# A change to a kernel

A Trainium2 kernel in raw Bass. Each change is traced through the code before it is run; then its result is given, and at the end why.

## The inputs

From the reference program:

~~~python
kernel_name = 'mk_seq_preln_d1_jaxref_r8_355e80'
_drawn_inputs = setup_inputs
def setup_inputs(seed: int=0):
    np.random.seed(seed)
    _w = jnp.asarray
    def _L0_attn_setup():
        import jax, jax.numpy as jnp
        import numpy as np
        D_MODEL = 128
        N_HEADS = 16
        D_K = D_MODEL // N_HEADS
        IDX_HEADS = 4
        IDX_DIM = 64
        TOP_K = 64
        ROPE_BASE = 1250
        NEG_INF = -1e+30
        def _rope(x):
            b, s, h, d = x.shape
            inv_freq = 1.0 / ROPE_BASE ** (jnp.arange(0, d, 2, dtype=jnp.float32) / d)
            t = jnp.arange(s, dtype=jnp.float32)
            freqs = jnp.outer(t, inv_freq)
            cos = jnp.cos(freqs)[None, :, None, :]
            sin = jnp.sin(freqs)[None, :, None, :]
            x1, x2 = (x[..., ::2], x[..., 1::2])
            o1 = x1 * cos - x2 * sin
            o2 = x2 * cos + x1 * sin
            return jnp.stack([o1, o2], axis=-1).reshape(b, s, h, d).astype(x.dtype)
        key = jax.random.key(seed)
        ks = jax.random.split(key, 6)
        B, S, D = (2, 256, D_MODEL)
        sd = 1.0 / np.sqrt(D)
        return {'x': jax.random.normal(ks[0], (B, S, D), jnp.float32), 'qkv_w': jax.random.uniform(ks[1], (3 * D, D), jnp.float32, -sd, sd), 'wo_w': jax.random.uniform(ks[2], (D, D), jnp.float32, -sd, sd), 'iq_w': jax.random.uniform(ks[3], (IDX_HEADS * IDX_DIM, D), jnp.float32, -sd, sd), 'ik_w': jax.random.uniform(ks[4], (IDX_DIM, D), jnp.float32, -sd, sd), 'iw_w': jax.random.uniform(ks[5], (IDX_HEADS, D), jnp.float32, -sd, sd)}
    _L0_attn_in = _L0_attn_setup()
    def _L0_ffn_setup():
        import jax, jax.numpy as jnp
        import numpy as np
        N_EMBD = 128
        N_STATE = 512
        key = jax.random.key(seed)
        k_x, k_w1, k_b1, k_w2, k_b2 = jax.random.split(key, 5)
        x = jax.random.normal(k_x, (4, 256, N_EMBD), dtype=jnp.float32)
        w1 = jax.random.normal(k_w1, (N_EMBD, N_STATE), dtype=jnp.float32) * (1.0 / np.sqrt(N_EMBD))
        b1 = jax.random.normal(k_b1, (N_STATE,), dtype=jnp.float32) * 0.02
        w2 = jax.random.normal(k_w2, (N_STATE, N_EMBD), dtype=jnp.float32) * (1.0 / np.sqrt(N_STATE))
        b2 = jax.random.normal(k_b2, (N_EMBD,), dtype=jnp.float32) * 0.02
        return {'x': x, 'w1': w1, 'b1': b1, 'w2': w2, 'b2': b2}
    _L0_ffn_in = _L0_ffn_setup()
    _d = {'L0_attn_x': _L0_attn_in['x'], 'L0_attn_qkv_w': _L0_attn_in['qkv_w'], 'L0_attn_wo_w': _L0_attn_in['wo_w'], 'L0_attn_iq_w': _L0_attn_in['iq_w'], 'L0_attn_ik_w': _L0_attn_in['ik_w'], 'L0_attn_iw_w': _L0_attn_in['iw_w'], 'L0_ffn_w1': _L0_ffn_in['w1'], 'L0_ffn_b1': _L0_ffn_in['b1'], 'L0_ffn_w2': _L0_ffn_in['w2'], 'L0_ffn_b2': _L0_ffn_in['b2']}
    _x0 = _d['L0_attn_x']
    _d['L0_attn_x'] = jax.random.normal(jax.random.fold_in(jax.random.key(seed), 1), (4, 1024, 128), dtype=_x0.dtype)
    del _x0
    return _d
def setup_inputs(seed=0):
    import zlib
    import numpy as np
    out = dict(_drawn_inputs(seed))
    spreads = {}
    factors = {'L0_ffn_b1': 5.116, 'L0_ffn_b2': 3.331}
    for name, (base, spread) in spreads.items():
        noise = np.random.default_rng([zlib.crc32(name.encode()), seed]).standard_normal(out[name].shape)
        drawn = base * np.exp(spread * noise) if base else spread * noise
        out[name] = jnp.asarray(drawn.astype(out[name].dtype))
    for name, factor in factors.items():
        out[name] = (out[name] * factor).astype(out[name].dtype)
    return out
~~~

## The kernel

This version passes the check below. Parts that the changes do not touch are left out, as marked.

~~~python
from contextlib import ExitStack
import concourse.bass as bass
from concourse import mybir
F32 = mybir.dt.float32
BF16 = mybir.dt.bfloat16
ALU = mybir.AluOpType
ACT = mybir.ActivationFunctionType
AX = mybir.AxisListType
P = 128
BANK = 512
B, S, D = 4, 1024, 128
HEADS, DK = 16, 8
IH, ID = 4, 64
TOPK = 64
STATE = 512
HG, HL = 4, 4
TILES = S // P
GROUPS = S // BANK
PARTS = 3
KROWS = PARTS * PARTS * DK
KC = KROWS + PARTS
# ... lines 22 to 28 left out
STEPS = [(hg, g, j) for hg in range(HG) for g in range(GROUPS) for j in range(4 * g + 4)]
CHUNKS = [(i, c, min(BANK, P * (i + 1) - c), h)
          for i in range(TILES) for c in range(0, P * (i + 1), BANK) for h in range(IH)]
NSTEP, NCHUNK, NPAIR = len(STEPS), len(CHUNKS), 2 * len(STEPS)
assert NSTEP == NCHUNK == 48
NGRP = HG * GROUPS
HALF_CHUNKS = 16
GROUP_END = [k for k in range(NSTEP) if k + 1 == NSTEP or STEPS[k + 1][:2] != STEPS[k][:2]]
def span(k):
    _, g, j = STEPS[k]
    t0 = max(P * j, BANK * g)
    return t0, BANK * (g + 1) - t0
# ... lines 41 to 47 stand in the diff
COST_SUM = sum(PAIR_COST)
def windows(first, last):
    return [first + (last - first) * sum(PAIR_COST[:p]) / COST_SUM for p in range(PAIRS + 1)]
def chunk_times(start, lead):
    times = []
    for c, (i, _, _, _) in enumerate(CHUNKS):
        p = i // 2
        mine = [x for x, ch in enumerate(CHUNKS) if ch[0] // 2 == p]
# ... lines 56 to 61 stand in the diff
    start = windows(0.0, 0.93)
# ... lines 63 to 72 stand in the diff
        events.setdefault((p, min(ROUNDS, r)), []).append((what, n))
    return chunks_at, events
SLOTS = 4
FIRST = 2
def plan_first():
    slots = SLOTS * (GROUPS * B - FIRST)
    start = windows(0.10, 0.85)
    chunks_at = [[] for _ in range(slots)]
    for c, aim in enumerate(chunk_times(start, 0.0)):
# ... lines 82 to 88 left out
CHUNKS_AT, EVENTS = plan_batch()
FIRST_CHUNKS, FIRST_ROUNDS = plan_first()
QK_DMAS = 3 + 5
INDEX_DMAS = 6 + 4
class Chain:
    def __init__(self, eng, sem):
        self.eng, self.sem, self.count = eng, sem, 0
# ... lines 96 to 98 left out
    def wait(self, behind=0):
        if self.count > behind:
            self.eng.wait_ge(self.sem, self.count - behind)
# ... lines 102 to 104 left out
    def step(self):
        self.count += 1
        self.eng.sem_inc(self.sem, 1)
        self.wait()
    def restart(self):
        self.count = 0
        self.eng.sem_clear(self.sem)
class Selection:
    def __init__(self, nc, ctx, iw_all):
        def sb(name, shape, dt):
            return ctx.enter_context(nc.sbuf_tensor(name, shape, dt))
        def sem(name):
            return ctx.enter_context(nc.semaphore(name))
# ... lines 118 to 125 left out
        self.hidden = sb("hidden", [P, TILES, S], BF16)
        self.dots_ps = ctx.enter_context(nc.psum_tensor("dots_ps", [P, 2, BANK], F32))
        self.s_iqk = [sem(f"index_operands_loaded{r}") for r in range(2)]
        self.s_dots = sem("dots_ready")
        self.s_relu = sem("relu_ready")
        self.s_relu_used = sem("relu_used")
        self.s_index = sem("index_ready")
        self.s_sel = sem("selected")
    def load(self, sp, t, b):
        for half in range(2):
            n = BANK * (half + 1)
            for combo, pair in enumerate(((0, 0), (1, 1), (0, 2))):
                for lo, part in enumerate(pair):
                    src = t["iq_parts"][b, part, :, :, BANK * half:BANK * (half + 1)]
                    sp.dma_start(self.iq_op[ID * lo:ID * lo + ID, half, combo],
                                 src.rearrange("h d t -> d h t")).then_inc(self.s_iqk[half], 16)
# ... lines 142 to 145 left out
    def dots(self, pe, n, c):
        i, c0, wd, h = CHUNKS[c]
        half = i // 4
        if c == 0:
            pe.wait_ge(self.s_iqk[0], 16 * INDEX_DMAS * n + 16 * INDEX_DMAS)
        if c == HALF_CHUNKS:
            pe.wait_ge(self.s_iqk[1], 16 * INDEX_DMAS * n + 16 * INDEX_DMAS)
        if c >= 2 or not isinstance(n, int):
            pe.wait_ge(self.s_relu, NCHUNK * n + c - 1)
        qc = slice(P * (i % 4), P * (i % 4) + P)
        for m, kc in enumerate((0, 0, 1)):
            last = self.nc.tensor.matmul(self.dots_ps[:, c % 2, 0:wd], self.iq_op[:, half, m, h, qc],
                                         self.ik_op[:, half, kc, c0:c0 + wd], start=(m == 0), stop=(m == 2))
        last.then_inc(self.s_dots, 1)
    def keep_positive(self, act, n, c):
        i, c0, wd, h = CHUNKS[c]
        act.wait_ge(self.s_dots, NCHUNK * n + c + 1)
        if c >= 4 or not isinstance(n, int):
            act.wait_ge(self.s_relu_used, NCHUNK * n + c - 3)
        self.nc.scalar.activation(self.relu[:, c % 4, 0:wd], self.dots_ps[:, c % 2, 0:wd],
                                  ACT.Relu).then_inc(self.s_relu, 1)
# ... lines 167 to 169 left out
    def combine(self, pool, chain, n, c):
        nc = self.nc
        i, c0, wd, h = CHUNKS[c]
        dst = self.index[:, i % RING, c0:c0 + wd]
        weight = self.iw_cur[:, i, h:h + 1]
        if h == 0 and c0 == 0 and (i >= RING or not isinstance(n, int)):
            pool.wait_ge(self.s_sel, TILES * n + i - RING + 1)
        pool.wait_ge(self.s_relu, NCHUNK * n + c + 1)
# ... lines 178 to 181 left out
        else:
            chain.link(nc.gpsimd.tensor_scalar(r, r, weight, 0.0, ALU.mult, ALU.add))
            pool.wait_ge(self.s_relu_used, NCHUNK * n + c)
# ... lines 185 to 222 left out
def project_and_select_first(nc, t, ident, identb, sel, v_all, iw_all, q_op, k_op, bound, s_init, s_qk):
    with ExitStack() as ctx:
        def sb(name, shape, dt):
            return ctx.enter_context(nc.sbuf_tensor(name, shape, dt))
# ... lines 227 to 422 left out
            def turned(n):
                if n >= 2:
                    act.wait_ge(s_mm, NPROD * (n - 1))
                act.wait_ge(s_t, n + 1)
                nc.scalar.copy(xT[:, n % 2], ps[:, 0]).then_inc(s_xT, 1)
# ... lines 428 to 475 left out
        def _(pool):
# ... lines 477 to 499 left out
            nc.gpsimd.memset(q_op[64:KC, 1], 0.0).then_inc(s_init, 1)
# ... lines 501 to 524 left out
        def _(pe):
# ... lines 526 to 529 left out
            def turn(n):
# ... lines 531 to 533 left out
                for j in range(NT):
                    last = nc.tensor.transpose(ps[:, 0, P * j:P * (j + 1)], xn[:, j], ident[:])
                last.then_inc(s_t, 1)
# ... lines 537 to 542 left out
            for n in range(NA):
# ... lines 544 to 559 left out
                for e in range(2):
                    for j in range(2):
                        tile = 2 * e + j
                        last = nc.tensor.matmul(ps[:, 1 + e, (P + IH) * j:(P + IH) * (j + 1)],
                                                xT[:, n % 2, P * tile:P * (tile + 1)],
                                                w[:, COL["v"]:COL["v"] + P + IH], start=True, stop=True)
                    last.then_inc(s_mm, 1)
                pe.wait_ge(s_rc, 2 * n + 2)
                pe.wait_ge(s_sq, 2 * n + 2)
                for m in range(2 * NT):
                    last = nc.tensor.matmul(ps[:, 3, HEADS * m:HEADS * (m + 1)],
                                            squares[:, m // NT, P * (m % NT):P * (m % NT + 1)], head_of[:],
                                            start=True, stop=True)
                last.then_inc(s_nm, 1)
# ... lines 574 to 581 left out
            for a in range(2):
                last = nc.tensor.transpose(ps[0:HEADS, 1, P * a:P * (a + 1)], peak2[:, a], ident[:])
            last.then_inc(s_pt, 1)
            pe.wait_ge(s_pk, 2)
            nc.tensor.matmul(ps[0:1, 2, 0:HEADS], peak_product[:], ident[0:HEADS, 0:HEADS], start=True,
                             stop=True).then_inc(s_hb, 1)
def attend_all(nc, t, ident, identb, sel, v_all, q_op, k_op, bound, s_qk, ffn):
    with ExitStack() as ctx:
        def sb(name, shape, dt):
# ... lines 591 to 596 stand in the diff
        probs = sb("probs", [P, PB, HL, BANK], F32)
# ... lines 598 to 613 stand in the diff
        s_hid = [sem("hidden_t_even_ready"), sem("hidden_t_odd_ready")]
        s_v = sem("values_placed")
        s_sc = sem("logits_ready")
        s_p = sem("probs_ready")
        s_pv = sem("pv_done")
        s_mask = sem("weights_masked")
        s_oc = sem("out_copied")
        s_ot = sem("out_turned")
        s_norm = sem("normalised")
        s_ms = sem("max_logits_ready")
        s_mt = sem("max_taken")
        s_mtop = sem("maxima_ready")
        s_mturn = sem("maxima_turned")
        s_neg = sem("neg_parts_ready")
        s_cl = sem("max_rows_loaded")
        s_st = sem("rows_stored")
        s_chv = sem("vector_chain")
        s_chp = sem("pool_chain")
# ... lines 632 to 658 stand in the diff
                    if hg == 2 and index:
                        next_index(b + 2)
            with sp.Fori(0, B - 2) as b:
                batch(b, True, True)
            batch(B - 2, True, False)
            ffn.load_weights(sp, t)
            sp.wait_ge(s_st, 16)
            for half in range(2):
                ffn.load_rows(sp, t, 0, half)
            batch(B - 1, False, False)
# ... lines 669 to 693 stand in the diff
                        nc.tensor.matmul(bank, q_op[0:KROWS, r, hl, P * i:P * (i + 1)],
                                         k_op[0:KROWS, r, hl, c0:c0 + wd], start=True, stop=False,
                                         skip_group_check=True)
                        for j in range(c0 // P, (c0 + wd) // P):
                            last = nc.tensor.matmul(bank[:, P * j - c0:P * j - c0 + P],
                                                    hidden_t[:, j, P * i:P * (i + 1)], identb[:],
# ... lines 700 to 712 stand in the diff
                    for e in range(2):
                        if 2 * p + e < hidden_heads:
                            nc.tensor.matmul(pair[:, e, 0:wd], identb[:], hidden_t[:, j, t0:t0 + wd],
                                             start=True, stop=False)
                    for e in range(2):
                        last = nc.tensor.matmul(pair[:, e, 0:wd], k_op[:, r, 2 * p + e, P * j:P * (j + 1)],
                                                q_op[:, r, 2 * p + e, t0:t0 + wd],
                                                start=(2 * p + e >= hidden_heads), stop=True)
                    last.then_inc(s_sc, 1)
            def weigh(b, k, masked=False):
                hg, g, j = STEPS[k]
                t0, wd = span(k)
                n = GROUPS * hg + g
                if k == 0:
                    pe.wait_ge(s_v, b + 1)
                if j == 0 and not (isinstance(b, int) and b == 0 and n == 0):
# ... lines 729 to 797 stand in the diff
                last_batch(B - 1, False)
        @block.scalar
        def _(act):
            def exponents(b, k, banks=2):
                t0, wd = span(k)
                act.wait_ge(s_pv, NSTEP * b + max(k - PB + 1, 0))
                for p in range(2):
                    act.wait_ge(s_sc, NPAIR * b + 2 * k + p + 1)
                    nc.scalar.activation(probs[:, k % PB, 2 * p:2 * p + 2, 0:wd],
                                         pair_banks[(2 * k + p) % banks][:, :, 0:wd],
                                         ACT.Exp, scale=LOGIT_SCALE).then_inc(s_p, 1)
            def copy_out(b, n):
# ... lines 810 to 842 stand in the diff
        def _(pool):
            chain = Chain(pool, s_chp)
            chain.link(nc.gpsimd.memset(v_op[:, :, :, DK:VW], 0.0))
            nc.gpsimd.memset(v_op[:, :, :, DK:DK + 1], 1.0).then_inc(s_fill, 1)
            pool.wait_ge(s_fill, 1)
            def place_values(b):
                pool.wait_ge(s_pv, NSTEP * b)
                nc.gpsimd.tensor_copy(v_op[:, :, :, 0:DK],
                                      v_all[:, bass.ds(TILES * b, TILES), :].rearrange("p j (h d) -> p j h d", h=HEADS)
                                      ).then_inc(s_v, 1)
            def store(b):
                pool.wait_ge(s_norm, NGRP * b + NGRP)
                pool.dma_start(t["rows"][b], rows_out[:]).then_inc(s_st, 16)
            with pool.Fori(0, B - 1) as b:
                place_values(b)
                sel.begin_combine(chain, b + 1)
                for c in range(NCHUNK):
                    sel.combine(pool, chain, b + 1, c)
                store(b)
            place_values(B - 1)
            store(B - 1)
        @block.vector
        def _(dve):
# ... lines 866 to 894 stand in the diff
                exact_chain.link(nc.vector.tensor_copy(neg_parts[:, 1], neg[:, 1]))
                nc.vector.tensor_tensor(neg_parts[:, 2], neg[:, 1], neg_parts[:, 1],
                                        ALU.subtract).then_inc(s_neg, 1)
            def normalise(b, n):
                hg, g = n // GROUPS, n % GROUPS
                dve.wait_ge(s_ot, NGRP * b + n + 1)
                if n == 0 and not (isinstance(b, int) and b == 0):
                    dve.wait_ge(s_st, 16 * b)
                src = ps_t[:].rearrange("p (c h v) -> p c h v", c=4, h=HL)
                chain.link(nc.vector.reciprocal(recip[:], src[:, :, :, DK]))
# ... lines 905 to 943 stand in the diff
FFN_DMAS = 5
class FinishInputs:
    def __init__(self, nc, ctx):
        def sb(name, shape):
            return ctx.enter_context(nc.sbuf_tensor(name, shape, F32))
# ... lines 949 to 958 left out
    def load_rows(self, sp, t, b, half):
        rows = t["rows"][b, :, self.NT * half:self.NT * (half + 1)]
        sp.dma_start(self.orow[:, half], rows).then_inc(self.s_x[half], 16)
        sp.dma_start(self.xs[:, half], t["x"][b, half]).then_inc(self.s_x[half], 16)
    def load_weights(self, sp, t):
        for dst, name in ((self.wo, "wo"), (self.w1, "w1"), (self.b1, "b1"), (self.w2, "w2"), (self.b2, "b2")):
            sp.dma_start(dst[:], t[name]).then_inc(self.s_w, 16)
def finish_all(nc, t, ident, ffn):
    with ExitStack() as ctx:
        def sb(name, shape, dt):
            return ctx.enter_context(nc.sbuf_tensor(name, shape, dt))
        def sem(name):
            return ctx.enter_context(nc.semaphore(name))
# ... lines 972 to 985 left out
        ps = ctx.enter_context(nc.psum_tensor("psf", [P, 8, BANK], F32))
# ... lines 987 to 989 left out
        s_x2 = sem("x2_ready")
# ... lines 991 to 998 left out
        s_y = sem("ffn_products")
        s_res = sem("result_ready")
        s_st = sem("result_stored")
        s_ch = sem("vector_chain_f")
# ... lines 1003 to 1019 stand in the diff
            def turn_attn(b, half):
                n = 2 * b + half
                pe.wait_ge(s_x[half], 32 * b + 32)
                pe.wait_ge(s_oT, n)
                for j in range(NT):
                    last = nc.tensor.transpose(ps[:, 0, P * j:P * (j + 1)], orow[:, half, j], ident[:])
                last.then_inc(s_ot, 1)
            def project(n):
                pe.wait_ge(s_x2, n)
                pe.wait_ge(s_oT, n + 1)
                for j in range(NT):
                    last = nc.tensor.matmul(ps[:, 1, P * j:P * (j + 1)], oT[:, P * j:P * (j + 1)], wo[:],
                                            start=True, stop=True)
                last.then_inc(s_pr, 1)
            def turn_xn(n):
                pe.wait_ge(s_xT, n)
                pe.wait_ge(s_xn, n + 1)
                for j in range(NT):
                    last = nc.tensor.transpose(ps[:, 2, P * j:P * (j + 1)], xn[:, j], ident[:])
                last.then_inc(s_t, 1)
            def batch(b, more):
                for half in range(2):
                    n = 2 * b + half
                    pe.wait_ge(s_g, NH * n)
                    pe.wait_ge(s_xT, n + 1)
# ... lines 1045 to 1056 stand in the diff
                        for m in range(NH):
# ... lines 1058 to 1063 stand in the diff
                project(half)
            turn_xn(0)
            with pe.Fori(0, B - 1) as b:
                batch(b, True)
            batch(B - 1, False)
        @block.scalar
        def _(act):
            def copy_attn(n):
                act.wait_ge(s_pr, n)
                act.wait_ge(s_ot, n + 1)
                nc.scalar.copy(oT[:], ps[:, 0]).then_inc(s_oT, 1)
            def copy_xn(n):
                act.wait_ge(s_h, NH * n)
                act.wait_ge(s_t, n + 1)
                nc.scalar.copy(xT[:], ps[:, 2]).then_inc(s_xT, 1)
            def batch(b, more):
                for half in range(2):
                    n = 2 * b + half
                    act.wait_ge(s_y, n)
# ... lines 1083 to 1090 stand in the diff
            copy_attn(0)
            copy_attn(1)
            copy_xn(0)
            with act.Fori(0, B - 1) as b:
                batch(b, True)
            batch(B - 1, False)
# ... lines 1097 to 1105 left out
        def _(dve):
            chain = Chain(dve, s_ch)
            def residual_and_norm(b, half):
# ... lines 1109 to 1113 left out
                nc.vector.tensor_tensor(x2[:, half].rearrange("p j d -> p (j d)"), ps[:, 1],
                                        xs[:, half].rearrange("p j d -> p (j d)"), ALU.add).then_inc(s_x2, 1)
                dve.wait_ge(s_x2, n + 1)
# ... lines 1117 to 1125 left out
                for j in range(NT):
                    last = nc.vector.tensor_scalar(xn[:, j], x2[:, half, j], mv[:, j, 0:1], rstd[:, j:j + 1],
                                                   ALU.subtract, ALU.mult)
                last.then_inc(s_xn, 1)
# ... lines 1130 to 1132 left out
            def batch(b, more):
                chain.restart()
                for half in range(2):
                    n = 2 * b + half
                    dve.wait_ge(s_y, n + 1)
                    dve.wait_ge(s_st, 32 * b)
                    nc.vector.tensor_tensor(res[:, half].rearrange("p j d -> p (j d)"), ps[:, 7],
                                            x2[:, half].rearrange("p j d -> p (j d)"), ALU.add).then_inc(s_res, 1)
                    if more:
                        residual_and_norm(b + 1, half)
# ... lines 1143 to 1148 left out
def build(nc, t):
    with ExitStack() as ctx:
        ident = ctx.enter_context(nc.sbuf_tensor("ident", [P, P], F32))
        ffn = FinishInputs(nc, ctx)
        with ExitStack() as inner:
            def sb(name, shape, dt):
                return inner.enter_context(nc.sbuf_tensor(name, shape, dt))
            identb = sb("identb", [P, P], BF16)
            v_all = sb("v_all", [P, B * TILES, P], F32)
            iw_all = sb("iw_all", [P, B * TILES, IH], F32)
            q_op = sb("q_op", [KC, 2, HL, S], BF16)
# ... lines 1160 to 1163 left out
            s_qk = [inner.enter_context(nc.semaphore(f"qk_loaded{r}")) for r in range(2)]
            sel = Selection(nc, inner, iw_all)
# ... lines 1166 to 1168 left out
def kernel(**inputs):
# ... lines 1170 to 1208 left out
    t["iq_parts"] = nc.dram_tensor("iq_parts", (B, PARTS, IH, ID, S), BF16, kind="Internal").ap()
    for name in ("q", "k", "ik"):
        rows = ID if name == "ik" else P
        t[name + "_parts"] = nc.dram_tensor(name + "_parts", (B, PARTS, rows, S), BF16, kind="Internal").ap()
# ... lines 1213 to 1218 left out
~~~

## The check

Each version is built for the chip and then run in the instruction-level simulator with its race detector on. The run must end, and the outputs must be finite and agree with the reference within bounds. A version can fail by a data race, a semaphore race, a deadlock, NaN or inf, wrong values, a read of memory that it has not written, or a refusal by the build. The simulator fills memory that was never written with NaN and refuses most reads of bytes that still belong to an earlier tile. The race detector takes semaphore waits and drains, with what follows from them, as order. Queue order serves between TensorE's matmuls and transposes, except in the row-tile case below; on another engine it does not order a compute instruction's write after an earlier compute instruction's read, whatever the distance. It also counts as data races, when nothing orders them, two engines on one PSUM bank and 32-partition quadrant, reads included; two matmuls from different row tiles of one tiling mode into one bank and quadrant; and two Pool instructions in which different Q7 cores both read or both write the same 16 partitions, the cores being counted from each operand's start partition. A wait on an engine's compute instruction covers its earlier compute instructions. Most reads of SBUF or PSUM bytes last written under another tensor's name are refused, padding included.

## Change 1, to the kernel above

~~~diff
--- before.py
+++ after.py
@@ -41,7 +41,7 @@
 ROUNDS = TOPK // 8
 PAIRS = TILES // 2
 PB = 3
-MASKED = slice(1, HL)
+UNMASKED = 1
 RING = 4
 EARLY = 2 * IH
 PAIR_COST = [2 * (2 * p + 1) + 3.0 for p in range(PAIRS)]
@@ -56,6 +56,13 @@
         share = (c - mine[0]) / len(mine)
         times.append(max(0.0, start[p - 1] - lead + (start[p] - start[p - 1]) * 0.85 * share) if p else -1.0)
     return times
+NTURN = 6
+NEXT_TURNS = {41: 0, 43: 1}
+TURNS = {0: (2, 3), 1: (4, 5)}
+EARLY_AT = {0: range(0, 3), 1: range(3, 6), 2: range(6, EARLY)}
+def turned_blocks(v):
+    g = int(v >= 2)
+    return [(j, max(4 * g, j), 4 * g + 4) for j in (2 * v - 4 * g, 2 * v - 4 * g + 1)]
 def plan_batch():
     wide = [span(k)[1] for k in range(NSTEP)]
     done = [sum(wide[:k + 1]) / sum(wide) for k in range(NSTEP)]
@@ -63,10 +70,11 @@
     chunks_at = [[] for _ in range(NSTEP)]
     for c, aim in enumerate(chunk_times(start, 0.02)):
         if aim >= 0.0:
-            chunks_at[next(k for k in range(NSTEP) if done[k] >= aim)].append(c)
+            chunks_at[max(len(EARLY_AT), next(k for k in range(NSTEP) if done[k] >= aim))].append(c)
     events = {}
     todo = [(done[k + 1] if k + 1 < NSTEP else 2.0, "norm", n) for n, k in enumerate(GROUP_END)]
-    todo += [(done[(NSTEP // HG) * hg - 2] if hg else -1.0, "max", hg) for hg in range(HG)]
+    todo += [(done[GROUP_END[n - 1] - 1] if n else -1.0, "max", n) for n in range(NGRP)]
+    todo += [(done[k], "turn", v) for k, v in NEXT_TURNS.items() if v == 0]
     for when, what, n in sorted(todo):
         p = max([x for x in range(PAIRS) if start[x] <= when], default=0)
         r = int(ROUNDS * max(when - start[p], 0) / (start[p + 1] - start[p]))
@@ -591,6 +599,8 @@
             return ctx.enter_context(nc.sbuf_tensor(name, shape, dt))
         def sem(name):
             return ctx.enter_context(nc.semaphore(name))
+        NMAX = (TILES // GROUPS) * HL
+        NCL = 16 * PARTS * HL
         v_op = sb("v_op", [P, TILES, HEADS, VW], F32)
         hidden = sel.hidden
         hidden_t = sb("hidden_t", [P, TILES, S], BF16)
@@ -598,16 +608,22 @@
         out_t = sb("out_t", [P, 2, BANK], F32)
         recip = sb("recip", [P, 4, HL], F32)
         rows_out = sb("rows_out", [P, TILES, D], F32)
-        top = sb("top", [P, TILES * HL], F32)
-        neg = sb("neg", [TILES * HL, 3, P], F32)
-        neg_parts = sb("neg_parts", [TILES * HL, PARTS, P], BF16)
+        top = sb("top", [P, NMAX], F32)
+        neg = sb("neg", [NMAX, 3, P], F32)
+        neg_parts = sb("neg_parts", [NMAX, PARTS, P], BF16)
         ps_s = ctx.enter_context(nc.psum_tensor("ps_s", [P, 4, BANK], F32))
         ps_o = ctx.enter_context(nc.psum_tensor("ps_o", [P, BANK], F32))
         ps_d = sel.dots_ps
         ps_t = ctx.enter_context(nc.psum_tensor("ps_t", [P, BANK], F32))
         pair_banks = [ps_s[:, 0:2], ps_s[:, 2:4], ps_d[:, 0:2]]
-        turn_banks = [ps_t[:].bitcast(BF16), ps_d[:, 0].bitcast(BF16),
-                      ps_s[:, 2].bitcast(BF16), ps_s[:, 3].bitcast(BF16)]
+        turn_bank = ps_t[:].bitcast(BF16)
+        def turned(v):
+            at = 0
+            for j, lo, hi in turned_blocks(v):
+                yield hidden_t[:, j, P * lo:P * hi], turn_bank[:, at:at + P * (hi - lo)]
+                at += P * (hi - lo)
+        def wait_turned(eng, b, v):
+            eng.wait_ge(s_hid[v % 2], NTURN // 2 * b + v // 2 + 1)
         s_relu, s_sel = sel.s_relu, sel.s_sel
         s_fill = sem("value_operand_filled")
         s_turned = sem("selection_turned")
@@ -632,27 +648,29 @@
         s_cht = sem("selection_chain")
         s_chm = sem("maxima_chain")
         block = ctx.enter_context(nc.Block())
-        NMAX = TILES * HL
         @block.sync
         def _(sp):
-            def load_maxima(b, hg):
-                sp.wait_ge(s_neg, HG * b + hg + 1)
-                sp.wait_ge(s_cl, 32)
+            def load_maxima(b, hg, g):
+                sp.wait_ge(s_neg, NGRP * b + GROUPS * hg + g + 1)
                 for p in range(PARTS):
-                    dst = q_op[KROWS + p:KROWS + p + 1, hg % 2].rearrange("o h (i t) -> o (h i) t", i=TILES)
-                    sp.dma_start(dst, neg_parts[:, p, :]).then_inc(s_cl, 16)
+                    for hl in range(HL):
+                        dst = q_op[KROWS + p:KROWS + p + 1, hg % 2, hl, BANK * g:BANK * (g + 1)]
+                        sp.dma_start(dst.rearrange("o (i t) -> o i t", i=TILES // GROUPS),
+                                     neg_parts[4 * hl:4 * hl + 4, p, :]).then_inc(s_cl, 16)
             src = bound["row"][:].rearrange("o (n t) -> o n t", n=1).broadcast_to([1, HL * S // BANK, BANK])
             for r in range(2):
                 sp.dma_start(q_op[KROWS:KROWS + 1, r].rearrange("o h (n t) -> o (h n) t", t=BANK), src)\
                   .then_inc(s_cl, 16)
             exact = sp.value_load(bound["exact"][0:1, 0:1], min_val=0, max_val=1)
+            sp.wait_ge(s_cl, 32)
             def next_index(b):
                 sp.wait_ge(sel.s_dots, NCHUNK * b)
                 sel.load(sp, t, b)
             def batch(b, more, index):
                 for hg in range(HG):
                     with sp.If(exact > 0):
-                        load_maxima(b, hg)
+                        for g in range(GROUPS):
+                            load_maxima(b, hg, g)
                     if hg + 2 < HG or more:
                         sp.wait_ge(s_sc, NPAIR * b + (NPAIR // HG) * (hg + 1))
                         load_head_group(sp, t, q_op, k_op, s_qk, b + (hg + 2) // HG, (hg + 2) % HG)
@@ -669,25 +687,30 @@
             sp.wait_ge(s_st, 16 * B)
         @block.tensor
         def _(pe):
-            def turn_selection(b, more):
-                pe.wait_ge(s_relu, NCHUNK * b + NCHUNK + (EARLY if more else 0))
-                pe.wait_ge(s_p, NPAIR * b)
-                pe.wait_ge(s_norm, NGRP * b)
-                pe.wait_ge(s_sel, TILES * b + TILES)
-                for j in range(TILES):
-                    if j >= 4:
-                        pe.wait_ge(s_hid[j % 2], TILES // 2 * b + (j - 4) // 2 + 1)
-                    for i in range(j, TILES):
-                        last = nc.tensor.transpose(turn_banks[j % 4][:, P * (i - j):P * (i - j + 1)],
-                                                   hidden[:, i, P * j:P * (j + 1)], identb[:])
-                    last.then_inc(s_turned, 1)
-            def row_maxima(b, hg):
+            def turn_selection(b, v, normalised):
+                pe.wait_ge(s_sel, TILES * b + (TILES // 2 if v < 2 else TILES))
+                pe.wait_ge(s_norm, normalised)
+                if v:
+                    wait_turned(pe, b, v - 1)
+                else:
+                    pe.wait_ge(s_hid[1], NTURN // 2 * b)
+                at = 0
+                for j, lo, hi in turned_blocks(v):
+                    for i in range(lo, hi):
+                        last = nc.tensor.transpose(turn_bank[:, at:at + P], hidden[:, i, P * j:P * (j + 1)], identb[:])
+                        at += P
+                last.then_inc(s_turned, 1)
+            def row_maxima(b, hg, g):
                 r = hg % 2
-                pe.wait_ge(s_p, NPAIR * b + (NPAIR // HG) * hg)
+                n = GROUPS * hg + g
+                first = NMAX * (NGRP * b + n)
+                pe.wait_ge(s_p, NPAIR * b + 2 * (GROUP_END[n - 1] + 1 if n else 0))
+                wait_turned(pe, b, 4 if g else 0)
+                wait_turned(pe, b, 5 if g else 1)
                 for m in range(NMAX):
-                    i, hl = m // HL, m % HL
+                    i, hl = 4 * g + m // HL, m % HL
                     if m >= 2:
-                        pe.wait_ge(s_mt, NMAX * (HG * b + hg) + m - 1)
+                        pe.wait_ge(s_mt, first + m - 1)
                     for c0 in range(0, P * (i + 1), BANK):
                         wd = min(BANK, P * (i + 1) - c0)
                         bank = ps_s[:, 2 * (m % 2) + c0 // BANK, 0:wd]
@@ -700,13 +723,15 @@
                                                     start=False, stop=(P * (j + 1) == c0 + wd),
                                                     skip_group_check=True)
                     last.then_inc(s_ms, 1)
-                pe.wait_ge(s_mtop, HG * b + hg + 1)
+                pe.wait_ge(s_mtop, NGRP * b + n + 1)
                 nc.tensor.transpose(ps_s[0:NMAX, 0, 0:P], top[:], ident[:]).then_inc(s_mturn, 1)
-                pe.wait_ge(s_cl, 32 + 16 * PARTS * (HG * b + hg + 1))
+                pe.wait_ge(s_cl, 32 + NCL * (NGRP * b + n + 1))
             def logits(b, k, hidden_heads=HL, banks=2):
                 hg, g, j = STEPS[k]
                 r = hg % 2
                 t0, wd = span(k)
+                if hg == 0:
+                    wait_turned(pe, b, 2 * g + j // 2)
                 for p in range(2):
                     pair = pair_banks[(2 * k + p) % banks]
                     pe.wait_ge(s_p, NPAIR * b + max(2 * k + p + 1 - banks, 0))
@@ -729,69 +754,79 @@
                     pe.wait_ge(s_oc, NGRP * b + n)
                 pe.wait_ge(s_p, NPAIR * b + 2 * k + 2)
                 if masked:
-                    pe.wait_ge(s_mask, k + 1)
+                    pe.wait_ge(s_mask, 2 * k + 2)
                 for hl in range(HL):
                     last = nc.tensor.matmul(ps_o[VW * hl:VW * (hl + 1), t0 - BANK * g:BANK],
                                             v_op[:, j, HL * hg + hl, :], probs[:, k % PB, hl, 0:wd],
                                             start=(j == 0), stop=(k in GROUP_END))
                 last.then_inc(s_pv, 1)
-            def turn_out(b, n):
+            def turn_out(b, n, more=False):
                 pe.wait_ge(s_oc, NGRP * b + n + 1)
                 if n:
                     pe.wait_ge(s_norm, NGRP * b + n)
+                if n == 0:
+                    wait_turned(pe, b, NTURN - 1)
+                if n == NGRP - 1 and more:
+                    wait_turned(pe, b + 1, 1)
                 for c in range(4):
                     last = nc.tensor.transpose(ps_t[:, P * c:P * (c + 1)], out_t[:, n % 2, P * c:P * (c + 1)],
                                                ident[:])
                 last.then_inc(s_ot, 1)
+            def load_done(b, hg):
+                pe.wait_ge(s_qk[hg % 2], 16 * QK_DMAS * (2 * b + hg // 2 + 1))
             def begin(b, k):
                 hg, g, j = STEPS[k]
-                if g == 0 and j == 0:
-                    pe.wait_ge(s_qk[hg % 2], 16 * QK_DMAS * (2 * b + hg // 2 + 1))
+                if j == 0:
+                    load_done(b, hg)
                     with pe.If(exact > 0):
-                        row_maxima(b, hg)
+                        row_maxima(b, hg, g)
                 logits(b, k)
-            def batch(b, more):
-                if more:
-                    for c in range(EARLY):
-                        sel.dots(pe, b + 1, c)
-                turn_selection(b, more)
-                for half in range(2):
-                    pe.wait_ge(s_hid[half], TILES // 2 * b + TILES // 2)
+            def batch(b):
                 begin(b, 0)
                 for k in range(NSTEP):
                     if k + 1 < NSTEP:
                         begin(b, k + 1)
+                    if k in TURNS:
+                        turn_selection(b, TURNS[k][0], NGRP * b)
                     weigh(b, k)
+                    if k in TURNS:
+                        turn_selection(b, TURNS[k][1], NGRP * b)
                     if k - 1 in GROUP_END:
                         turn_out(b, GROUP_END.index(k - 1))
-                    if more:
-                        for c in CHUNKS_AT[k]:
-                            sel.dots(pe, b + 1, c)
-                turn_out(b, NGRP - 1)
+                    for c in EARLY_AT.get(k, []):
+                        sel.dots(pe, b + 1, c)
+                    for c in CHUNKS_AT[k]:
+                        sel.dots(pe, b + 1, c)
+                    if k in NEXT_TURNS:
+                        turn_selection(b + 1, NEXT_TURNS[k], NGRP * b + NGRP - 1)
+                turn_out(b, NGRP - 1, True)
             def last_batch(b, exact_maxima):
                 def begin_last(k):
                     hg, g, j = STEPS[k]
-                    if g == 0 and j == 0:
-                        pe.wait_ge(s_qk[hg % 2], 16 * QK_DMAS * (2 * b + hg // 2 + 1))
+                    if j == 0:
+                        load_done(b, hg)
                         if exact_maxima:
-                            row_maxima(b, hg)
-                    logits(b, k, HL if exact_maxima else MASKED.start, banks=3)
+                            row_maxima(b, hg, g)
+                    logits(b, k, HL if exact_maxima else UNMASKED, banks=3)
                 begin_last(0)
                 begin_last(1)
                 for k in range(NSTEP):
                     if k + 2 < NSTEP:
                         begin_last(k + 2)
+                    if k in TURNS:
+                        turn_selection(b, TURNS[k][0], NGRP * b)
                     weigh(b, k, masked=True)
+                    if k in TURNS:
+                        turn_selection(b, TURNS[k][1], NGRP * b)
                     if k - 1 in GROUP_END:
                         turn_out(b, GROUP_END.index(k - 1))
                 turn_out(b, NGRP - 1)
             pe.wait_ge(s_cl, 32)
             exact = pe.value_load(bound["exact"][0:1, 0:1], min_val=0, max_val=1)
+            for v in range(2):
+                turn_selection(0, v, 0)
             with pe.Fori(0, B - 1) as b:
-                batch(b, True)
-            turn_selection(B - 1, False)
-            for half in range(2):
-                pe.wait_ge(s_hid[half], TILES // 2 * B)
+                batch(b)
             with pe.If(exact > 0):
                 last_batch(B - 1, True)
             with pe.If(exact < 1):
@@ -810,33 +845,36 @@
                 act.wait_ge(s_pv, NSTEP * b + GROUP_END[n] + 1)
                 act.wait_ge(s_ot, NGRP * b + max(n - 1, 0))
                 nc.scalar.copy(out_t[:, n % 2], ps_o[:]).then_inc(s_oc, 1)
-            def take_turned(b):
-                for j in range(1, TILES, 2):
-                    act.wait_ge(s_turned, TILES * b + j + 1)
-                    act.wait_ge(s_sc, NPAIR * b)
-                    nc.scalar.copy(hidden_t[:, j, P * j:S], turn_banks[j % 4][:, 0:S - P * j]).then_inc(s_hid[1], 1)
-            def batch(b, more):
-                if more:
-                    for c in range(EARLY):
-                        sel.keep_positive(act, b + 1, c)
-                take_turned(b)
+            def take_turned(b, v):
+                act.wait_ge(s_turned, NTURN * b + v + 1)
+                for dst, src in turned(v):
+                    last = nc.scalar.copy(dst, src)
+                last.then_inc(s_hid[1], 1)
+            def batch(b):
                 exponents(b, 0)
                 for k in range(NSTEP):
                     if k + 1 < NSTEP:
                         exponents(b, k + 1)
+                    if k in TURNS:
+                        take_turned(b, TURNS[k][1])
                     if k in GROUP_END:
                         copy_out(b, GROUP_END.index(k))
-                    if more:
-                        for c in CHUNKS_AT[k]:
-                            sel.keep_positive(act, b + 1, c)
+                    for c in EARLY_AT.get(k, []):
+                        sel.keep_positive(act, b + 1, c)
+                    for c in CHUNKS_AT[k]:
+                        sel.keep_positive(act, b + 1, c)
+                    if NEXT_TURNS.get(k) == 1:
+                        take_turned(b + 1, 1)
+            take_turned(0, 1)
             with act.Fori(0, B - 1) as b:
-                batch(b, True)
-            take_turned(B - 1)
+                batch(b)
             exponents(B - 1, 0, 3)
             exponents(B - 1, 1, 3)
             for k in range(NSTEP):
                 if k + 2 < NSTEP:
                     exponents(B - 1, k + 2, 3)
+                if k in TURNS:
+                    take_turned(B - 1, TURNS[k][1])
                 if k in GROUP_END:
                     copy_out(B - 1, GROUP_END.index(k))
         @block.gpsimd
@@ -866,29 +904,24 @@
             chain = Chain(dve, s_chv)
             picks = Chain(dve, s_cht)
             exact_chain = Chain(dve, s_chm)
-            def take_turned(b):
-                for j in range(0, TILES, 2):
-                    dve.wait_ge(s_turned, TILES * b + j + 1)
-                    dve.wait_ge(s_sc, NPAIR * b)
-                    nc.vector.tensor_copy(hidden_t[:, j, P * j:S],
-                                          turn_banks[j % 4][:, 0:S - P * j]).then_inc(s_hid[0], 1)
-            def maxima(b, hg):
+            def take_turned(b, v):
+                dve.wait_ge(s_turned, NTURN * b + v + 1)
+                for dst, src in turned(v):
+                    last = nc.vector.tensor_copy(dst, src)
+                last.then_inc(s_hid[0], 1)
+            def maxima(b, n):
                 exact_chain.restart()
                 for m in range(NMAX):
-                    i = m // HL
-                    dve.wait_ge(s_ms, NMAX * (HG * b + hg) + m + 1)
-                    if P * (i + 1) <= BANK:
-                        src, axis = ps_s[:, 2 * (m % 2), 0:P * (i + 1)], AX.X
-                    else:
-                        src = ps_s[:].rearrange("p c t -> p (c t)")[:, 2 * BANK * (m % 2):2 * BANK * (m % 2) + P * (i + 1)]
-                        axis = AX.X
-                    last = nc.vector.tensor_reduce(top[:, TILES * (m % HL) + i:TILES * (m % HL) + i + 1], src, axis, ALU.max)
-                    last.then_inc(s_mt, 1)
-                dve.wait_ge(s_mt, NMAX * (HG * b + hg + 1))
+                    i, hl = 4 * (n % GROUPS) + m // HL, m % HL
+                    dve.wait_ge(s_ms, NMAX * (NGRP * b + n) + m + 1)
+                    src = ps_s[:, 2 * (m % 2):2 * (m % 2) + 2].rearrange("p c t -> p (c t)")[:, 0:P * (i + 1)]
+                    nc.vector.tensor_reduce(top[:, 4 * hl + i % 4:4 * hl + i % 4 + 1], src, AX.X,
+                                            ALU.max).then_inc(s_mt, 1)
+                dve.wait_ge(s_mt, NMAX * (NGRP * b + n + 1))
                 dve.sem_inc(s_mtop, 1)
-                dve.wait_ge(s_mturn, HG * b + hg + 1)
-                if not (isinstance(b, int) and b == 0 and hg == 0):
-                    dve.wait_ge(s_cl, 32 + 16 * PARTS * (HG * b + hg))
+                dve.wait_ge(s_mturn, NGRP * b + n + 1)
+                if n or not isinstance(b, int):
+                    dve.wait_ge(s_cl, 32 + NCL * (NGRP * b + n))
                 exact_chain.link(nc.vector.tensor_scalar(neg[:, 0], ps_s[0:NMAX, 0, 0:P], -1.0, None, ALU.mult))
                 exact_chain.link(nc.vector.tensor_copy(neg_parts[:, 0], neg[:, 0]))
                 exact_chain.link(nc.vector.tensor_tensor(neg[:, 1], neg[:, 0], neg_parts[:, 0], ALU.subtract))
@@ -905,39 +938,46 @@
                 dst = rows_out[:, 4 * g:4 * g + 4, 32 * hg:32 * hg + 32].rearrange("p c (h d) -> p c h d", h=HL)
                 rb = recip[:].rearrange("p c (h o) -> p c h o", o=1).broadcast_to([P, 4, HL, DK])
                 nc.vector.tensor_tensor(dst, src[:, :, :, 0:DK], rb, ALU.mult).then_inc(s_norm, 1)
-            def batch(b, more):
+            def batch(b):
                 chain.restart()
                 picks.restart()
-                take_turned(b)
                 for p in range(PAIRS):
                     for r in range(ROUNDS + 1):
                         for what, n in EVENTS.get((p, r), []):
                             if what == "norm":
                                 normalise(b, n)
+                            elif what == "turn":
+                                take_turned(b + 1, n)
                             else:
                                 with dve.If(exact > 0):
                                     maxima(b, n)
-                        if more and r < ROUNDS:
+                                if n == 0:
+                                    for v in range(2, NTURN, 2):
+                                        take_turned(b, v)
+                        if r < ROUNDS:
                             sel.select(dve, picks, b + 1, p, r)
             def mask(b, k):
                 hg, g, j = STEPS[k]
                 t0, wd = span(k)
-                heads = HL - MASKED.start
-                dve.wait_ge(s_p, NPAIR * b + 2 * k + 2)
-                w = probs[:, k % PB, MASKED, 0:wd]
-                bias = hidden_t[:, j, t0:t0 + wd].rearrange("p (o t) -> p o t", o=1).broadcast_to([P, heads, wd])
-                nc.vector.scalar_tensor_tensor(w, bias, -1.0, w, ALU.is_ge, ALU.mult).then_inc(s_mask, 1)
+                for p, heads in ((1, slice(UNMASKED, 2)), (2, slice(2, HL))):
+                    dve.wait_ge(s_p, NPAIR * b + 2 * k + p)
+                    w = probs[:, k % PB, heads, 0:wd]
+                    bias = hidden_t[:, j, t0:t0 + wd].rearrange("p (o t) -> p o t", o=1)
+                    nc.vector.scalar_tensor_tensor(w, bias.broadcast_to([P, heads.stop - heads.start, wd]), -1.0, w,
+                                                   ALU.is_ge, ALU.mult).then_inc(s_mask, 1)
             exact = dve.value_load(bound["exact"][0:1, 0:1], min_val=0, max_val=1)
+            take_turned(0, 0)
             with dve.Fori(0, B - 1) as b:
-                batch(b, True)
+                batch(b)
             chain.restart()
-            take_turned(B - 1)
-            dve.wait_ge(s_hid[1], TILES // 2 * B)
             for k in range(NSTEP):
-                if k % (NSTEP // HG) == 0:
+                hg, g, j = STEPS[k]
+                if j == 0:
                     with dve.If(exact > 0):
-                        maxima(B - 1, k // (NSTEP // HG))
+                        maxima(B - 1, GROUPS * hg + g)
                 mask(B - 1, k)
+                if k in TURNS:
+                    take_turned(B - 1, TURNS[k][0])
                 if k - 2 in GROUP_END:
                     normalise(B - 1, GROUP_END.index(k - 2))
             normalise(B - 1, NGRP - 1)
@@ -1003,17 +1043,20 @@
         block = ctx.enter_context(nc.Block())
         @block.sync
         def _(sp):
-            def batch(b, more):
+            def batch(b, loads):
                 for half in range(2):
                     n = 2 * b + half
-                    if more:
-                        sp.wait_ge(s_x2, n + 1)
-                        ffn.load_rows(sp, t, b + 1, half)
+                    if half < loads:
+                        sp.wait_ge(s_x2, n + 2)
+                        ffn.load_rows(sp, t, b + 1 + half, 1 - half)
                     sp.wait_ge(s_res, n + 1)
                     sp.dma_start(t["out"][b, half], res[:, half]).then_inc(s_st, 16)
-            with sp.Fori(0, B - 1) as b:
-                batch(b, True)
-            batch(B - 1, False)
+            sp.wait_ge(s_x2, 1)
+            ffn.load_rows(sp, t, 1, 0)
+            with sp.Fori(0, B - 2) as b:
+                batch(b, 2)
+            batch(B - 2, 1)
+            batch(B - 1, 0)
             sp.wait_ge(s_st, 16 * 2 * B)
         @block.tensor
         def _(pe):
@@ -1045,12 +1088,8 @@
                     for m in range(NH):
                         nc.tensor.matmul(ps[:, 3 + m], w1[:, P * m:P * (m + 1)], xT[:], start=True,
                                          stop=True).then_inc(s_h, 1)
-                        if m == 1 and more:
-                            turn_attn(b + 1, half)
-                    if half == 0 or more:
-                        turn_xn(n + 1)
                     if more:
-                        project(n + 2)
+                        turn_attn(b + 1, half)
                     pe.wait_ge(s_res, n)
                     pe.wait_ge(s_g, NH * n + NH)
                     for j in range(NT):
@@ -1058,6 +1097,10 @@
                             last = nc.tensor.matmul(ps[:, 7, P * j:P * (j + 1)], h[:, m, P * j:P * (j + 1)],
                                                     w2[:, m], start=(m == 0), stop=(m == NH - 1))
                     last.then_inc(s_y, 1)
+                    if half == 0 or more:
+                        turn_xn(n + 1)
+                    if more:
+                        project(n + 2)
             pe.wait_ge(s_w, 16 * FFN_DMAS)
             for half in range(2):
                 turn_attn(0, half)
@@ -1083,8 +1126,8 @@
                     for m in range(NH):
                         act.wait_ge(s_h, NH * n + m + 1)
                         nc.scalar.activation(h[:, m], ps[:, 3 + m], ACT.Gelu, bias=b1[:, m:m + 1]).then_inc(s_g, 1)
-                        if m == 1 and more:
-                            copy_attn(n + 2)
+                    if more:
+                        copy_attn(n + 2)
                     if half == 0 or more:
                         copy_xn(n + 1)
             act.wait_ge(s_w, 16 * FFN_DMAS)
~~~

### Trace

1. Hunks in order.
   - Constants: `UNMASKED = 1`; `NTURN`, `NEXT_TURNS`, `TURNS`, `EARLY_AT`, `turned_blocks`.
   - `plan_batch`: early chunks go at k = 0..2, others at k >= 3; "max" events become one per group; one "turn" event is added.
   - Tensors: `top`, `neg`, `neg_parts` shrink to 16 rows; one `turn_bank` over `ps_t` replaces four banks.
   - sync: maxima loads per (hg, g), 12 DMAs each, on `s_cl`.
   - PE: six turns per batch, woven into the steps; `s_relu`, `s_p` and whole-`s_hid` waits go.
   - `weigh`/`mask`: two mask instructions per step, `s_mask` 2k+2.
   - ACT and DVE: `take_turned(b, v)`, odd v on ACT, even on DVE.
   - `finish_all`: row loads shifted, PE and ACT orders changed.

2. Turn sizes. v=0 gives j=0 blocks 0..3 and j=1 blocks 1..3: 7 blocks, 896 bf16. v=1: 2+1. v=2 and v=3: 8 blocks each, 1024 bf16 = 2048 bytes, exactly one bank. v=4: 7; v=5: 3. Destination columns start at max(4g, j) blocks, which is `t0` in `span`. `logits` with hg=0 waits `wait_turned(pe, b, 2 * g + j // 2)`: g=0, j=3 is v=1; g=1, j=0 is v=2; j=7 is v=5. Every block read is therefore written and waited for.

3. Counts. The turn order is 0,1 before the loop, 2..5 at k=0,1, then 0,1 of b+1 at k=41,43. `s_turned` values 6b+v+1 follow that order. `s_hid[v % 2]` gets three increments a batch, matching 3b + v//2 + 1.

4. Is `ps_t` shared without conflict? Turn v>0 waits for the copy of v-1. Turn 0 of b+1 waits `s_hid[1]` >= 3(b+1) and `s_norm` >= 8b+7; `turn_out(6)` is issued at k=40, before k=41. `turn_out(7)` waits `wait_turned(pe, b + 1, 1)`. Turn 2 of b+1 waits `s_norm` 8(b+1), so `normalise(7)` has read. `turn_out(0)` waits for v=5. The bank passes by semaphore each time.

5. Does writing `hidden_t` for b+1 at k=41 destroy values batch b still reads? v=0,1 write columns below 512. Steps 40..47 are hg=3, g=1, with `t0 >= 512`, and `row_maxima` at g=1 uses i >= 4. The last low-column reader is k=39, issued on PE at k=38. PE matmuls complete in program order, as the Trainium skill's TensorE page states, so `s_turned` of the later transpose covers it. v >= 2 of b+1 comes after all of batch b on PE. This is safe without the removed `s_sc` wait.

6. `hidden` overwritten too early? Batch b's turns 2..5 read tiles 4..7 while DVE selects b+1 into tiles 0,1 first. Tiles 0..3 were last read by v=0,1, and DVE waits `s_turned` for v=4 at its first event. Turn 5 reads tiles 6,7; DVE writes those at p=3, after `normalise(0)` waited on `s_ot`, whose transposes follow turn 5 on PE. Ordered.

7. DVE event positions. Pair costs 5,9,13,17 give starts 0, .106, .296, .571, .93. "max" 0 has time -1 and lands first at (0,0), with turns 2 and 4 after it, outside the `If`. done[41] = 16128/18432 = .875, so "turn" 0 is at (3,6); norm 6 at done[40] = .847 is also (3,6) but sorts first. PE turn 0 needs `s_sel` 8(b+1)+4, i.e. pairs 0 and 1 done: true by p=3. No cycle there.

8. Could early chunks block? All eight p=1 chunks land at k=3. Their tiles 2,3 need `s_sel` 8n-1 and 8n, from the previous selection. p=2 chunks start at k=4 and need `s_sel` 8n+1; DVE reaches that after norm 0 at (0,7), which needs `turn_out(0)`. On PE at k=4 `turn_out(0)` precedes the chunks, and ACT's `copy_out(0)` at k=3 precedes its `keep_positive` calls. p=3 and norm 1 repeat this at k=12. It advances.

9. Start of a batch on three queues. PE: begin 0, begin 1, turn 2, weigh 0, turn 3, dots 0..2. ACT: exponents 0, 1, copy v=3, relu 0..2. DVE: copies 2, 4. Turn 3 needs DVE v=2, turn 4 needs ACT v=3, turn 5 needs DVE v=4; each consumer precedes nothing it waits on.

10. Last batch: the removed `s_relu` wait guarded `ps_d`, which `pair_banks[2]` uses from k=1. That pair waits `s_p` >= 96·3 (the max term is 0). Those exponents follow every `keep_positive` on ACT, the last chunk lying near time .51, and a wait covers earlier instructions of the engine. Closed. DVE: mask 0, copy 2, mask 1, copy 4; PE: turn 2, weigh 0, turn 3; then begin 3, turn 4, weigh 1, turn 5; then begin 4, which wants v=2. ACT copies 3 and 5 after exponents 2 and 3. No cycle.

11. Masks read ACT-written `hidden_t` with no `s_hid[1]` wait. The mask waits `s_p` 2k+1 or 2k+2; that exponent waited `s_sc`, from logits issued after PE's `wait_turned`. For hg > 0 PE waited earlier still. Pair 0 holds heads 0,1 and slice(1,2) needs only it; slice(2,4) waits for the second. `weigh` takes 2k+2. Operands remain same-partition SBUF. Ordered.

12. Exact path. `top` column 4hl + i%4 matches `neg_parts[4 * hl:4 * hl + 4]`; NCL = 192 and each full count is waited for before `neg_parts` is rewritten. max n at done[GROUP_END[n-1]-1] precedes norm n-1, matching PE, where `row_maxima` in `begin(k+1)` precedes that `turn_out`. sync serves g=0 then g=1 before awaiting `s_sc`.

13. `finish_all`, loads. `load_rows(1,0)` waits `s_x2` 1. Trip b=0: (1,1) at 2, (2,0) at 3; batch B-2 loads (3,1) at 6. Each slot's preceding residual has read `xs`, and `orow` through `s_pr`. `turn_attn(b+1, half)` always finds its load issued.

14. `finish_all`, PE. `y(n)` needs `s_g`, which ACT posts before `copy_attn(n+2)` and `copy_xn(n+1)`. `turn_xn(n+1)` now follows `y(n)`, so `s_y` no longer covers its read of `xn`. May `residual_and_norm(n+2)` overwrite `xn`? Its waits in 1109-1113 and 1117-1125 are left out; yet it reads bank 1 from `project(n+2)`, which PE issues after `turn_xn(n+1)`, and in the prologue both projects precede `turn_xn(0)`, so `s_y` could never have served there. No fault shows in the printed lines.

15. Weighing: no printed line gives a failure. The riskiest access is the early write of `hidden_t` columns below 512 at k=41, closed by `t0 = max(P * j, BANK * g)` and PE order through `s_turned`. The remaining doubt is the unseen waits in `residual_and_norm`. The forecast is a pass.

Verdict before the run: it passes the check (chance of passing: 83 in 100).

### Result

The version passed the check.

## Why change 1 passed

A near version failed with a data race:

~~~text
PsumBankConflict: PSUM bank conflict (core 0): Activation READ(ps_t) and the earlier DVE READ(ps_t) both use PSUM bank 7, partitions 0-31, and nothing orders them: the earlier instruction is DVE instruction #332 and engine Activation is only synchronized with DVE instructions through #331.
Prior Instruction I-9941 : DVE TensorCopy wait:S[selection_turned]>=1 out=[dt.bfloat16@hidden_t_set:[[8192, 128], [1, 512]]] in=[dt.bfloat16@ps_t_set:[[1024, 128], [1, 512]]]  update:S[hidden_t_even_ready]++1
[cut]
~~~

From that version to this one (the hunks that bear on the fault; 8 others are left out):

~~~diff
--- before.py
+++ after.py
@@ -618,9 +618,11 @@
         pair_banks = [ps_s[:, 0:2], ps_s[:, 2:4], ps_d[:, 0:2]]
         turn_bank = ps_t[:].bitcast(BF16)
-        def turned(v, e):
-            blocks = turned_blocks(v)
-            j, lo, hi = blocks[e]
-            at = P * (blocks[0][2] - blocks[0][1]) if e else 0
-            return hidden_t[:, j, P * lo:P * hi], turn_bank[:, at:at + P * (hi - lo)]
+        def turned(v):
+            at = 0
+            for j, lo, hi in turned_blocks(v):
+                yield hidden_t[:, j, P * lo:P * hi], turn_bank[:, at:at + P * (hi - lo)]
+                at += P * (hi - lo)
+        def wait_turned(eng, b, v):
+            eng.wait_ge(s_hid[v % 2], NTURN // 2 * b + v // 2 + 1)
         s_relu, s_sel = sel.s_relu, sel.s_sel
         s_fill = sem("value_operand_filled")
@@ -689,6 +691,8 @@
                 pe.wait_ge(s_sel, TILES * b + (TILES // 2 if v < 2 else TILES))
                 pe.wait_ge(s_norm, normalised)
-                for e in range(2):
-                    pe.wait_ge(s_hid[e], NTURN * b + v)
+                if v:
+                    wait_turned(pe, b, v - 1)
+                else:
+                    pe.wait_ge(s_hid[1], NTURN // 2 * b)
                 at = 0
                 for j, lo, hi in turned_blocks(v):
@@ -845,6 +848,7 @@
             def take_turned(b, v):
                 act.wait_ge(s_turned, NTURN * b + v + 1)
-                dst, src = turned(v, 1)
-                nc.scalar.copy(dst, src).then_inc(s_hid[1], 1)
+                for dst, src in turned(v):
+                    last = nc.scalar.copy(dst, src)
+                last.then_inc(s_hid[1], 1)
             def batch(b):
                 exponents(b, 0)
@@ -860,8 +864,7 @@
                     for c in CHUNKS_AT[k]:
                         sel.keep_positive(act, b + 1, c)
-                    if k in NEXT_TURNS:
-                        take_turned(b + 1, NEXT_TURNS[k])
-            for v in range(2):
-                take_turned(0, v)
+                    if NEXT_TURNS.get(k) == 1:
+                        take_turned(b + 1, 1)
+            take_turned(0, 1)
             with act.Fori(0, B - 1) as b:
                 batch(b)
@@ -904,6 +907,7 @@
             def take_turned(b, v):
                 dve.wait_ge(s_turned, NTURN * b + v + 1)
-                dst, src = turned(v, 0)
-                nc.vector.tensor_copy(dst, src).then_inc(s_hid[0], 1)
+                for dst, src in turned(v):
+                    last = nc.vector.tensor_copy(dst, src)
+                last.then_inc(s_hid[0], 1)
             def maxima(b, n):
                 exact_chain.restart()
@@ -963,6 +967,5 @@
                                                    ALU.is_ge, ALU.mult).then_inc(s_mask, 1)
             exact = dve.value_load(bound["exact"][0:1, 0:1], min_val=0, max_val=1)
-            for v in range(2):
-                take_turned(0, v)
+            take_turned(0, 0)
             with dve.Fori(0, B - 1) as b:
                 batch(b)
~~~

The easiest place to break is `ps_t`, one PSUM bank that PE fills and that ACT and DVE both empty. In the near version each turn was shared: `turned(v, 0)` went to DVE and `turned(v, 1)` to ACT. Both waited for the same `s_turned` value, `NTURN * b + v + 1`, and neither waited for the other. The message shows this for the first turn: the DVE TensorCopy waits `selection_turned>=1`, reads 512 bf16 elements per partition of `ps_t`, and collides with an Activation read of `ps_t` in bank 7, which nothing orders. The partner is likely ACT's copy of j=1 from `take_turned(0, 0)`; its id is cut.

Here `turned(v)` yields both blocks to one engine: even v on DVE, odd v on ACT, as in `take_turned(0, 1)` on ACT and `take_turned(0, 0)` on DVE. The next turn starts only after `wait_turned(pe, b, v - 1)`, or, for v=0, after `pe.wait_ge(s_hid[1], NTURN // 2 * b)`. So DVE's read, PE's write and ACT's read of the bank follow one another by semaphore.

The deciding rule is the check's, which counts two engines on one bank and quadrant, reads included. The Trainium skill's PSUM page agrees: a ScalarE read beside a VectorE read raises the error even on disjoint columns.

On a chip. No chip run of this version is shown, and a pass in the simulator leaves that open.

The trace in hindsight. The forecast was right. Step 4 decided it: "Turn v>0 waits for the copy of v-1", with step 3's alternating counts. It never stated that two engines reading the bank are themselves a conflict, which is what the near version met.

Step 1 says that `top` shrinks to 16 rows, which is false: `top` keeps its P rows and shrinks to 16 columns, while `neg` and `neg_parts` shrink to 16 rows. Nothing later rests on it.

Step 10: "the last chunk lying near time .51" is a little high. It aims at .276 + .275 × .85 × 15/16 = .495, which lands at k=23; the order it argued still holds.

Step 14 left `xn` open on left-out lines of `residual_and_norm`; the pass settles that for the simulator's check. Step 8 rests partly on the unprinted body of `select` for when `s_sel` rises. The exact branch's execution cannot be told from the pass.

To carry over. When the emptying of one PSUM bank is divided between ACT and DVE, check that their reads are ordered against each other, not only after PE's write, even where the columns differ.
